# A change to a kernel

A Trainium2 kernel in raw Bass. Each change is traced through the code before it is run; then its result is given, and at the end why.

## The inputs

From the reference program:

~~~python
kernel_name = 'mk_cond_resid_d1_seqx_r2_0a40cd'
_drawn_inputs = setup_inputs
def setup_inputs(seed: int=0):
    np.random.seed(seed)
    _w = jnp.asarray
    def _rec_inputs():
        import jax
        import jax.numpy as jnp
        _rk = jax.random.key(seed)
        x = -0.000125 + 0.9999 * jax.random.normal(jax.random.fold_in(_rk, 1), (8, 512, 512), jnp.float32)
        _lenS = 512 - jax.random.randint(jax.random.fold_in(_rk, 7), (8,), 0, max(1, 512 // 4) + 1, jnp.int32)
        _lenS2 = 512 - jax.random.randint(jax.random.fold_in(_rk, 8), (8,), 0, max(1, 512 // 4) + 1, jnp.int32)
        cond_1024 = -0.00493535 + 1.00056 * jax.random.normal(jax.random.fold_in(_rk, 11), (8, 512), jnp.float32)
        return (x, cond_1024)
    x, cond_1024 = _rec_inputs()
    def _L0_cond_setup():
        import jax, jax.numpy as jnp
        import numpy as np
        INPUT_DIM = 512
        LATENT_DIM = 512
        key = jax.random.key(seed)
        ks = jax.random.split(key, 8)
        B, T = (64, 256)
        concat_dim = INPUT_DIM + LATENT_DIM
        s = lambda fan_in: 1.0 / np.sqrt(fan_in)
        return {'x': jax.random.normal(ks[0], (B, T, INPUT_DIM), dtype=jnp.float32), 'h0': jax.random.normal(ks[1], (B, LATENT_DIM), dtype=jnp.float32), 'w_W': jax.random.uniform(ks[2], (concat_dim, 2 * LATENT_DIM), jnp.float32, -s(concat_dim), s(concat_dim)), 'w_b': jax.random.uniform(ks[3], (2 * LATENT_DIM,), jnp.float32, -s(concat_dim), s(concat_dim)), 'wx_W': jax.random.uniform(ks[4], (INPUT_DIM, LATENT_DIM), jnp.float32, -s(INPUT_DIM), s(INPUT_DIM)), 'wx_b': jax.random.uniform(ks[5], (LATENT_DIM,), jnp.float32, -s(INPUT_DIM), s(INPUT_DIM)), 'wh_W': jax.random.uniform(ks[6], (LATENT_DIM, LATENT_DIM), jnp.float32, -s(LATENT_DIM), s(LATENT_DIM)), 'wh_b': jax.random.uniform(ks[7], (LATENT_DIM,), jnp.float32, -s(LATENT_DIM), s(LATENT_DIM))}
    _L0_cond_all = _L0_cond_setup()
    _L0_cond_in = {k: v for k, v in _L0_cond_all.items() if k in ('w_W', 'w_b', 'wx_W', 'wx_b', 'wh_W', 'wh_b')}
    del _L0_cond_all
    return {'x': x, 'cond_1024': cond_1024, 'L0_cond_w_W': _L0_cond_in['w_W'], 'L0_cond_w_b': _L0_cond_in['w_b'], 'L0_cond_wx_W': _L0_cond_in['wx_W'], 'L0_cond_wx_b': _L0_cond_in['wx_b'], 'L0_cond_wh_W': _L0_cond_in['wh_W'], 'L0_cond_wh_b': _L0_cond_in['wh_b']}
def setup_inputs(seed=0):
    import zlib
    import numpy as np
    out = dict(_drawn_inputs(seed))
    spreads = {}
    factors = {'L0_cond_w_b': 25.789, 'L0_cond_wx_b': 2.765, 'L0_cond_wh_b': 5.617}
    for name, (base, spread) in spreads.items():
        noise = np.random.default_rng([zlib.crc32(name.encode()), seed]).standard_normal(out[name].shape)
        drawn = base * np.exp(spread * noise) if base else spread * noise
        out[name] = jnp.asarray(drawn.astype(out[name].dtype))
    for name, factor in factors.items():
        out[name] = (out[name] * factor).astype(out[name].dtype)
    return out
~~~

## The kernel

This version passes the check below. Lines that stand in the diff are not repeated here, as marked.

~~~python
import concourse.bass as bass
from concourse import mybir
from contextlib import ExitStack
F32 = mybir.dt.float32
ALU = mybir.AluOpType
# ... lines 6 to 15 stand in the diff
    STEPS = 16
# ... lines 17 to 35 stand in the diff
    HALF = REGION + 2
    ctx = ExitStack()
    with ctx:
        def sb(name, shape, dt=F32):
            return ctx.enter_context(nc.sbuf_tensor(name, shape, dt))
        def sem(name):
            return ctx.enter_context(nc.semaphore(name))
# ... lines 43 to 108 stand in the diff
        def held(eng, value):
            return value if isinstance(value, int) else eng.snap(value)
        @block.sync
        def _(sp):
# ... lines 113 to 285 stand in the diff
                dve.wait_ge(z_ready[o], nxt)
# ... lines 287 to 369 stand in the diff
    from concourse.bass_utils import run_bass_kernel_spmd
    x, cond = np.asarray(x), np.asarray(cond_1024)
    w_W, wx_W, wh_W = np.asarray(L0_cond_w_W), np.asarray(L0_cond_wx_W), np.asarray(L0_cond_wh_W)
    w_b, wx_b, wh_b = np.asarray(L0_cond_w_b), np.asarray(L0_cond_wx_b), np.asarray(L0_cond_wh_b)
# ... lines 374 to 405 stand in the diff
    return np.ascontiguousarray(got.reshape(B, T, D))
~~~

## The check

Each version is built for the chip and then run in the instruction-level simulator with its race detector on. The run must end, and the outputs must be finite and agree with the reference within bounds. A version can fail by a data race, a semaphore race, a deadlock, NaN or inf, wrong values, a read of memory that it has not written, or a refusal by the build. The simulator fills memory that was never written with NaN and refuses most reads of bytes that still belong to an earlier tile.

## Change 1, to the kernel above

~~~diff
--- before.py
+++ after.py
@@ -6,10 +6,9 @@
 ACT = mybir.ActivationFunctionType
 P = 128
 Q = 32
-def build(nc, x, h0, w_h, w_x, b_x, b_h, out):
+def build(nc, x, h0, w_h, w_x, b_x, b_h, x_rows, out):
     KC, T, B = x.shape[1], x.shape[2], x.shape[3]
     GATES = 3
-    R, M, Z = range(GATES)
     HALVES = 2
     HC = KC // HALVES
     HB = HC * B
@@ -17,19 +16,22 @@
     RING = 4
     BLOCKS = T // STEPS
     TOK = STEPS * B
-    UNITS = HALVES * GATES * HC
-    S = STEPS - 1
     TILES = P // Q
-    COLS = GATES * P
-    x_list = [(u, k) for u in range(UNITS) for k in range(KC)]
-    X_EACH = len(x_list) // STEPS
-    X_UNITS = RING * X_EACH // KC
-    X_ENDS = [[u for u, k in x_list[X_EACH * s:X_EACH * (s + 1)] if k == KC - 1] for s in range(STEPS)]
-    RM_A = (0, P, 0)
-    RMZ_B = (P, P + P // 2, 1)
-    Z_A = (2 * P + P // 2, P // 2, 2)
-    GROUP_BANKS = 3
-    WX_PARTS = 6
+    GROUPS = T // RING
+    GT = RING * B
+    PER_BLOCK = STEPS // RING
+    SLOTS = 2
+    W = HC * Q
+    COLS = HALVES * GATES * W
+    RM_AT = [0, 4 * W]
+    Z_AT = [2 * W, 3 * W]
+    M_AT = [0, 5 * W]
+    M = [0, 1]
+    R = [1, 0]
+    RM_BANK = [0, 2]
+    Z_BANK = [1, 3]
+    X_BANK = 4
+    ROWS = Q // B
     PAIR = 2
     TRI = 3
     REGION = HB * TRI
@@ -43,66 +45,58 @@
         def halves(name):
             return [sem(f"{name}{o}") for o in range(HALVES)]
         x_sb = sb("x_sb", [P, KC, T * B])
-        x_next = sb("x_next", [P, RING, KC, TOK])
-        wx_step = sb("wx_step", [P, RING, X_EACH, P])
-        wx = sb("wx", [P, UNITS, KC, P])
+        x_grp = sb("x_grp", [P, KC, GT])
+        wx = sb("wx", [P, KC, TILES, COLS])
         wh = sb("wh", [P, KC, TILES, COLS])
-        bias_x = sb("bias_x", [P, UNITS])
-        bias_h = sb("bias_h", [P, KC])
-        xg = sb("xg", [P, 2, STEPS, UNITS, B])
+        bias_x = sb("bias_x", [P, COLS])
+        xs = sb("xs", [P, COLS])
+        xs_biased = sb("xs_biased", [P, COLS])
+        ahead = sb("ahead", [P, SLOTS, RING, COLS])
         h_0 = sb("h_0", [P, KC, B])
         h = sb("h", [P, RING, HALVES, HALF])
         y = sb("y", [P, 2, KC, STEPS, B])
-        turned = sb("turned", [P, HALVES, GATES, HC, Q])
-        add = sb("add", [P, 2, HALVES, GATES, HB, PAIR])
-        pre_r = sb("pre_r", [P, HALVES, HB])
-        pre_z = sb("pre_z", [P, HALVES, HB])
+        turned_rm = sb("turned_rm", [P, HALVES, ROWS // PAIR, 2, HB, PAIR])
+        turned_z = sb("turned_z", [P, HALVES, HC, Q])
         m_by = sb("m_by", [P, HALVES, HB, PAIR])
         m_pre = sb("m_pre", [P, HALVES, HB, PAIR])
         h_by = sb("h_by", [P, HALVES, HB, TRI])
         warm = sb("warm", [P, KC])
         ps = ctx.enter_context(nc.psum_tensor("ps", [P, 8, 512], F32))
-        X_BANK = 4
         def h_of(s, k):
             o, ci = divmod(k, HC)
             at = 1 + TRI * B * ci + 1
             return h[:, s % RING, o, at:at + TRI * (B - 1) + 1:TRI]
-        def product_of(o, g):
-            return turned[:, o, g, :, 0:B]
-        def x_of(par, o, g):
-            return add[:, par, o, g, :, 1].rearrange("p (c b) -> p c b", b=B)
-        bias_loaded = sem("bias_loaded")
-        h0_loaded = sem("h0_loaded")
-        wh_loaded = sem("wh_loaded")
-        wx_loaded = [sem(f"wx_loaded{i}") for i in range(WX_PARTS)]
         x0_loaded = sem("x0_loaded")
         x_loaded = sem("x_loaded")
-        x_next_loaded = [sem(f"x_next_loaded{r}") for r in range(RING)]
-        wx_step_loaded = [sem(f"wx_step_loaded{r}") for r in range(RING)]
+        x_grp_loaded = [sem(f"x_grp_loaded{k}") for k in range(KC)]
+        wx_loaded = [sem(f"wx_loaded{k}") for k in range(KC)]
+        wh_loaded = sem("wh_loaded")
+        bias_x_loaded = sem("bias_x_loaded")
+        bias_h_loaded = sem("bias_h_loaded")
+        h0_loaded = sem("h0_loaded")
         y_stored = sem("y_stored")
+        x_left = sem("x_left")
+        ahead_loaded = [sem(f"ahead_loaded{i}") for i in range(SLOTS)]
+        LANDED = 2 * TILES * 16
         start_h = sem("start_h")
-        ps_cleared = sem("ps_cleared")
         constants = sem("constants")
-        rm_a_done = sem("rm_a_done")
-        z_a_done = sem("z_a_done")
-        rmz_b_done = sem("rmz_b_done")
-        rm_a_turned = sem("rm_a_turned")
-        z_a_turned = sem("z_a_turned")
-        rm_b_turned = sem("rm_b_turned")
-        z_b_turned = sem("z_b_turned")
+        ahead_cleared = sem("ahead_cleared")
+        bits_set = sem("bits_set")
+        rm_done = halves("rm_done")
+        z_done = halves("z_done")
+        rm_turned = halves("rm_turned")
+        z_turned = halves("z_turned")
         x_product = sem("x_product")
-        x_used = [sem(f"x_used{r}") for r in range(RING - 1)]
-        r_summed = halves("r_summed")
-        z_summed = halves("z_summed")
+        x_used = [sem(f"x_used{k}") for k in range(KC)]
+        x_taken = sem("x_taken")
+        x_biased = sem("x_biased")
+        rm_ahead = halves("rm_ahead")
+        z_ahead = halves("z_ahead")
         r_ready = halves("r_ready")
         z_ready = halves("z_ready")
         m_pre_ready = halves("m_pre_ready")
         tanh_ready = halves("tanh_ready")
         h_ready = halves("h_ready")
-        x_placed = sem("x_placed")
-        hm_ready = halves("hm_ready")
-        xg_ready = sem("xg_ready")
-        xg_turned = sem("xg_turned")
         y_added = sem("y_added")
         y_taken = sem("y_taken")
         block = ctx.enter_context(nc.Block())
@@ -113,173 +107,197 @@
             sp.sem_inc(y_stored, 2 * 16)
             x_flat = x.rearrange("p c t b -> p c (t b)")
             out_flat = out.rearrange("p c t b -> p c (t b)")
-            wx_flat = w_x.rearrange("p u k n -> p (u k) n")
+            def load_x_grp(k, cols):
+                sp.dma_start(x_grp[:, k], x_flat[:, k, cols]).then_inc(x_grp_loaded[k], 16)
+            def put_ahead(slot, turn):
+                sp.dma_start(x_rows, xs_biased[:, :]).then_inc(x_left, 16)
+                sp.wait_ge(x_left, turn)
+                of = x_rows.rearrange("(j t b) n -> j b t n", t=RING, b=B)
+                for j in range(TILES):
+                    at = Q * j
+                    sp.dma_start(ahead[at:at + B, slot, :, W:COLS - W], of[j, :, :, W:COLS - W])\
+                        .then_inc(ahead_loaded[slot], 16)
+                    sp.dma_start(ahead[at + B:at + 2 * B, slot], of[j]).then_inc(ahead_loaded[slot], 16)
             sp.dma_start(x_sb[:, :, 0:TOK], x_flat[:, :, 0:TOK]).then_inc(x0_loaded, 16)
-            for i in range(WX_PARTS):
-                us = slice(i * UNITS // WX_PARTS, (i + 1) * UNITS // WX_PARTS)
-                sp.dma_start(wx[:, us], w_x[:, us]).then_inc(wx_loaded[i], 16)
-                if i == 0:
-                    sp.dma_start(bias_x[:, :], b_x).then_inc(bias_loaded, 16)
-                    sp.dma_start(bias_h[:, :], b_h).then_inc(bias_loaded, 16)
-                    sp.dma_start(h_0[:, :, :], h0).then_inc(h0_loaded, 16)
+            for k in range(KC):
+                sp.dma_start(wx[:, k], w_x[:, k]).then_inc(wx_loaded[k], 16)
+            sp.dma_start(bias_x[:, :], b_x).then_inc(bias_x_loaded, 16)
+            sp.wait_ge(ahead_cleared, 1)
+            for j in range(TILES):
+                for o in range(HALVES):
+                    to = ahead[Q * j:Q * j + B].rearrange("p s t n -> p (s t) n")
+                    sp.dma_start(to[:, :, M_AT[o]:M_AT[o] + W], b_h[j, o]).then_inc(bias_h_loaded, 16)
+            sp.dma_start(h_0[:, :, :], h0).then_inc(h0_loaded, 16)
             for k in range(KC):
                 sp.dma_start(wh[:, k], w_h[:, k]).then_inc(wh_loaded, 16)
-            def load_wx(s):
-                sp.dma_start(wx_step[:, s % RING], wx_flat[:, s * X_EACH:(s + 1) * X_EACH])\
-                    .then_inc(wx_step_loaded[s % RING], 16)
-            for r in range(RING):
-                load_wx(r)
-                sp.dma_start(x_next[:, r], x_flat[:, :, TOK:2 * TOK]).then_inc(x_next_loaded[r], 16)
+            for k in range(KC):
+                load_x_grp(k, slice(2 * GT, 3 * GT))
             sp.dma_start(x_sb[:, :, TOK:2 * TOK], x_flat[:, :, TOK:2 * TOK]).then_inc(x_loaded, 16)
+            for g in range(2):
+                sp.wait_ge(x_biased, g + 1)
+                put_ahead(g, (g + 1) * 16)
             with sp.Fori(0, BLOCKS) as i:
-                after = sp.snap((i + 2) % BLOCKS)
-                cols = bass.ds(sp.snap(after * TOK), TOK)
+                cols = bass.ds(sp.snap((i + 2) % BLOCKS * TOK), TOK)
                 sp.wait_ge(x_loaded, sp.snap(i * 16 + 16))
                 sp.dma_start(x_sb[:, :, cols], x_flat[:, :, cols]).then_inc(x_loaded, 16)
-                for s in range(STEPS):
-                    if s % RING == 0:
-                        turn = sp.snap(i * (STEPS // RING) + (s // RING + 1))
-                    if s % RING < RING - 1:
-                        sp.wait_ge(x_used[s % RING], turn)
-                    else:
-                        sp.wait_ge(x_product, sp.snap(i * UNITS + (s // RING + 1) * X_UNITS + UNITS))
-                    load_wx((s + RING) % STEPS)
-                    if s >= STEPS - RING:
-                        sp.dma_start(x_next[:, s % RING], x_flat[:, :, cols]).then_inc(x_next_loaded[s % RING], 16)
+                for g in range(PER_BLOCK):
+                    turn = sp.snap(i * PER_BLOCK + (g + 1))
+                    grp_cols = bass.ds(sp.snap((i * PER_BLOCK + (g + 3)) % GROUPS * GT), GT)
+                    for k in range(KC):
+                        sp.wait_ge(x_used[k], turn)
+                        load_x_grp(k, grp_cols)
+                    sp.wait_ge(x_biased, sp.snap(i * PER_BLOCK + (g + 3)))
+                    put_ahead(g % SLOTS, sp.snap((i * PER_BLOCK + (g + 3)) * 16))
                 sp.wait_ge(y_added, sp.snap(i * STEPS + 2 * STEPS))
                 sp.sem_inc(y_taken, 1)
                 sp.dma_start(out_flat[:, :, bass.ds(sp.snap(i * TOK), TOK)],
                              y[:, bass.ds(sp.snap(i % 2), 1)].rearrange("p a c t b -> p (a c) (t b)"))\
                     .then_inc(y_stored, 16)
             sp.wait_ge(x_loaded, (BLOCKS + 1) * 16)
-            for r in range(RING):
-                sp.wait_ge(wx_step_loaded[r], (T // RING + 1) * 16)
-                sp.wait_ge(x_next_loaded[r], (BLOCKS + 1) * 16)
+            for k in range(KC):
+                sp.wait_ge(x_grp_loaded[k], (GROUPS + 1) * 16)
+            for slot in range(SLOTS):
+                sp.wait_ge(ahead_loaded[slot], (GROUPS // SLOTS + 1) * LANDED)
             sp.wait_ge(y_stored, 16 * (BLOCKS + 2))
         @block.tensor
         def _(pe):
-            def x_product_of(u, k, w, moving):
+            def x_products(k, stands):
                 for j in range(TILES):
-                    at = slice(Q * j, Q * (j + 1))
-                    mm = pe.matmul(ps[at, X_BANK + u % X_UNITS, 0:TOK], w[:, at], moving,
+                    mm = pe.matmul(ps[Q * j:Q * (j + 1), X_BANK, 0:COLS], stands, wx[:, k, j, :],
                                    start=(k == 0), stop=(k == KC - 1), tile_position=(0, Q * j))
-                if k == KC - 1:
-                    mm.then_inc(x_product, 1)
                 return mm
-            def first_x_products():
-                for u, k in x_list:
-                    if k == 0 and u >= X_UNITS:
-                        pe.wait_ge(xg_ready, u - X_UNITS + 1)
-                    if k == 0 and u * WX_PARTS % UNITS == 0:
-                        pe.wait_ge(wx_loaded[u * WX_PARTS // UNITS], 16)
-                    x_product_of(u, k, wx[:, u, k, :], x_sb[:, k, 0:TOK])
-            def x_products(i, s):
-                pe.wait_ge(wx_step_loaded[s], held(pe, i * 16 + 16))
-                pe.wait_ge(x_next_loaded[s], held(pe, (i // (STEPS // RING)) * 16 + 16))
-                for n in range(X_EACH):
-                    u, k = divmod(s * X_EACH + n, KC)
-                    if k == 0:
-                        pe.wait_ge(xg_ready, held(pe, i * X_UNITS + (UNITS - X_UNITS + u + 1)))
-                    last = x_product_of(u, k, wx_step[:, s, n, :], x_next[:, s, k, :])
-                if s < RING - 1:
-                    last.then_inc(x_used[s], 1)
-            def products(group, half, s):
-                at, cols, bank = group
+            def products(bank, at, cols, half, s):
                 for k in range(half * HC, (half + 1) * HC):
                     for j in range(TILES):
                         mm = pe.matmul(ps[Q * j:Q * j + B, bank, 0:cols], h_of(s - 1, k),
-                                       wh[:, k, j, at:at + cols], start=(k == 0), stop=(k == KC - 1),
-                                       tile_position=(0, Q * j))
+                                       wh[:, k, j, at:at + cols], start=False, stop=(k == KC - 1),
+                                       skip_group_check=True, tile_position=(0, Q * j))
                 return mm
-            def step(t0, s):
-                nxt = held(pe, t0 + (s + 1))
-                pe.wait_ge(h_ready[0], nxt)
-                products(RM_A, 0, s)
-                pe.wait_ge(z_b_turned, nxt)
-                products(RMZ_B, 0, s)
-                pe.wait_ge(h_ready[1], nxt)
-                products(RM_A, 1, s).then_inc(rm_a_done, 1)
-                products(Z_A, 0, s)
-                products(Z_A, 1, s).then_inc(z_a_done, 1)
-                products(RMZ_B, 1, s).then_inc(rmz_b_done, 1)
+            def rm(o, half, s):
+                return products(RM_BANK[o], RM_AT[o], 2 * W, half, s)
+            def z(o, half, s):
+                return products(Z_BANK[o], Z_AT[o], W, half, s)
+            pe.wait_ge(start_h, 1)
+            pe.wait_ge(wx_loaded[0], 16)
+            for o in range(HALVES):
+                for bank, cols in ((RM_BANK[o], 2 * W), (Z_BANK[o], W)):
+                    for j in range(TILES):
+                        mm = pe.matmul(ps[Q * j:Q * (j + 1), bank, 0:cols], h[:, 0, 0, 0:Q], wx[:, 0, j, 0:cols],
+                                       start=True, stop=True, tile_position=(0, Q * j))
+            mm.then_inc(bits_set, 1)
             pe.wait_ge(x0_loaded, 16)
-            first_x_products()
+            for g in range(2):
+                if g:
+                    pe.wait_ge(x_taken, g)
+                for k in range(KC):
+                    if g == 0 and k:
+                        pe.wait_ge(wx_loaded[k], 16)
+                    last = x_products(k, x_sb[:, k, GT * g:GT * (g + 1)])
+                last.then_inc(x_product, 1)
             pe.wait_ge(wh_loaded, KC * 16)
-            pe.wait_ge(ps_cleared, 1)
-            with nc.Fori(0, T // RING, engines=(mybir.EngineType.PE,), hint_back_edge=True) as i:
+            pe.wait_ge(z_ahead[1], 1)
+            with nc.Fori(0, GROUPS, engines=(mybir.EngineType.PE,), hint_back_edge=True) as i:
                 t0 = pe.snap(i * RING)
                 for s in range(RING):
-                    step(t0, s)
-                    x_products(i, s)
+                    nxt = held(pe, t0 + (s + 1))
+                    pe.wait_ge(h_ready[0], nxt)
+                    rm(0, 0, s)
+                    if s == 0:
+                        loaded = held(pe, i * 16 + 16)
+                    pe.wait_ge(z_ahead[0], nxt)
+                    rm(1, 0, s)
+                    if s == 0:
+                        taken = held(pe, i + 2)
+                    z(0, 0, s)
+                    pe.wait_ge(h_ready[1], nxt)
+                    rm(0, 1, s).then_inc(rm_done[0], 1)
+                    z(0, 1, s).then_inc(z_done[0], 1)
+                    rm(1, 1, s).then_inc(rm_done[1], 1)
+                    z(1, 0, s)
+                    z(1, 1, s).then_inc(z_done[1], 1)
+                    pe.wait_ge(x_grp_loaded[s], loaded)
+                    if s == 0:
+                        pe.wait_ge(x_taken, taken)
+                    last = x_products(s, x_grp[:, s, :])
+                    last.then_inc(x_used[s], 1)
+                    if s == RING - 1:
+                        pe.sem_inc(x_product, 1)
         @block.scalar
         def _(act):
-            def empty(u, which, unit0):
-                act.wait_ge(bias_loaded, 2 * 16)
-                act.wait_ge(x_product, unit0 + (u + 1))
-                dst = xg[:, which, :, u, :].rearrange("p a t b -> p (a t) b")
-                act.activation(dst, ps[:, X_BANK + u % X_UNITS, 0:TOK].rearrange("p (t b) -> p t b", b=B),
-                               ACT.Identity, bias=bias_x[:, u:u + 1]).then_inc(xg_ready, 1)
-            def place_x(which, s):
-                dst = add[:, s % 2].rearrange("p o g i w -> p (o g i) w")[:, :, 1]
-                act.activation(dst, xg[:, which, s].rearrange("p a u b -> p (a u b)"), ACT.Copy).then_inc(x_placed, 1)
-            def reset(o, nxt):
-                act.wait_ge(r_summed[o], nxt)
-                act.activation(m_by[:, o, :, 1], pre_r[:, o, :], ACT.Sigmoid).then_inc(r_ready[o], 1)
-            def update(o, nxt):
-                act.wait_ge(z_summed[o], nxt)
-                act.activation(h_by[:, o, :, 2], pre_z[:, o, :], ACT.Sigmoid).then_inc(z_ready[o], 1)
-            def new(o, s, nxt):
-                act.wait_ge(m_pre_ready[o], nxt)
+            def put_rm(o, slot, t):
+                at = RM_AT[o]
+                act.activation(ps[:, RM_BANK[o], 0:2 * W], ahead[:, slot, t, at:at + 2 * W], ACT.Copy)\
+                    .then_inc(rm_ahead[o], 1)
+            def put_z(o, slot, t):
+                at = Z_AT[o]
+                act.activation(ps[:, Z_BANK[o], 0:W], ahead[:, slot, t, at:at + W], ACT.Copy).then_inc(z_ahead[o], 1)
+            def take_x():
+                return act.activation(xs[:, :], ps[:, X_BANK, 0:COLS], ACT.Copy).then_inc(x_taken, 1)
+            def reset(o):
+                act.activation(m_by[:, o, :, 1], turned_rm[:, o, 0, R[o], :, 0], ACT.Sigmoid).then_inc(r_ready[o], 1)
+            def update(o):
+                act.activation(h_by[:, o, :, 2].rearrange("p (c b) -> p c b", b=B), turned_z[:, o, :, 0:B], ACT.Sigmoid)\
+                    .then_inc(z_ready[o], 1)
+            def new(o, s):
                 n_twice = h[:, (s - 1) % RING, o, 1:1 + REGION].rearrange("p (i w) -> p i w", w=TRI)[:, :, 0::2]
                 act.activation(n_twice, m_pre[:, o, :, 1].unsqueeze(2).to_broadcast([P, HB, 2]), ACT.Tanh)\
                     .then_inc(tanh_ready[o], 1)
-            def step(t0, s, this, other, unit0):
+            def step(i, t0, s):
                 nxt = held(act, t0 + (s + 1))
-                reset(0, nxt)
-                update(0, nxt)
-                new(0, s, nxt)
-                reset(1, nxt)
-                update(1, nxt)
-                new(1, s, nxt)
-                for u in X_ENDS[s]:
-                    empty(u, other, unit0)
-                if s < S:
-                    place_x(this, s + 1)
-                else:
-                    act.wait_ge(xg_ready, unit0 + UNITS)
-                    act.sem_inc(xg_turned, 1)
-                    place_x(other, 0)
-            act.wait_ge(bias_loaded, 2 * 16)
-            act.activation(warm[:, :], bias_h[:, :], ACT.Sigmoid)
-            for u in range(UNITS):
-                empty(u, slice(0, 1), 0)
-            act.wait_ge(xg_ready, UNITS)
-            place_x(slice(0, 1), 0)
+                slot, t = (s + 1) // RING % SLOTS, (s + 1) % RING
+                if t == 0:
+                    turn = held(act, (i * (PER_BLOCK // SLOTS) + ((s + 1) // RING // SLOTS + 1)) * LANDED)
+                act.wait_ge(rm_turned[0], nxt)
+                reset(0)
+                if t == 0:
+                    act.wait_ge(ahead_loaded[slot], turn)
+                put_rm(0, slot, t)
+                act.wait_ge(z_turned[0], nxt)
+                update(0)
+                act.wait_ge(m_pre_ready[0], nxt)
+                new(0, s)
+                act.wait_ge(rm_turned[1], nxt)
+                put_rm(1, slot, t)
+                reset(1)
+                put_z(0, slot, t)
+                act.wait_ge(z_turned[1], nxt)
+                put_z(1, slot, t)
+                update(1)
+                act.wait_ge(m_pre_ready[1], nxt)
+                new(1, s)
+                if s % RING == RING - 1:
+                    act.wait_ge(x_product, held(act, i * PER_BLOCK + (s // RING + 3)))
+                    act.wait_ge(x_biased, held(act, i * PER_BLOCK + (s // RING + 2)))
+                    take_x()
+            act.wait_ge(h0_loaded, 16)
+            act.activation(warm[:, :], h_0[:, :, 0], ACT.Sigmoid)
+            for g in range(2):
+                act.wait_ge(x_product, g + 1)
+                if g:
+                    act.wait_ge(x_biased, g)
+                take_x()
+            act.wait_ge(bits_set, 1)
+            act.wait_ge(bias_h_loaded, HALVES * TILES * 16)
+            act.wait_ge(ahead_loaded[0], LANDED)
+            for o in range(HALVES):
+                put_rm(o, 0, 0)
+                put_z(o, 0, 0)
             with nc.Fori(0, BLOCKS, engines=(mybir.EngineType.Activation,), hint_back_edge=True) as i:
                 t0 = act.snap(i * STEPS)
-                this = bass.ds(act.snap(i % 2), 1)
-                other = bass.ds(act.snap((i + 1) % 2), 1)
-                unit0 = act.snap(i * UNITS + UNITS)
                 for s in range(STEPS):
-                    step(t0, s, this, other, unit0)
+                    step(i, t0, s)
         @block.vector
         def _(dve):
-            def turn(bank, at, o, g0, g1):
-                cols = (g1 - g0) * HC * Q
-                return dve.transpose(turned[:, o, g0:g1].rearrange("p g c q -> p (g c) q"),
-                                     ps[:, bank, at:at + cols].rearrange("p (c q) -> p c q", q=Q))
-            def sum_r(o, par, nxt):
-                dve.tensor_tensor(pre_r[:, o].rearrange("p (c b) -> p c b", b=B), product_of(o, R), x_of(par, o, R),
-                                  ALU.add).then_inc(r_summed[o], 1)
-            def sum_z(o, par, nxt):
-                dve.tensor_tensor(pre_z[:, o].rearrange("p (c b) -> p c b", b=B), product_of(o, Z), x_of(par, o, Z),
-                                  ALU.add).then_inc(z_summed[o], 1)
-            def mix_m(o, par, nxt):
+            def turn_rm(o):
+                return dve.transpose(turned_rm[:, o].rearrange("p r g (c b) w -> p (g c) r w b", b=B),
+                                     ps[:, RM_BANK[o], 0:2 * W].rearrange("p (c q) -> p c q", q=Q))
+            def turn_z(o):
+                return dve.transpose(turned_z[:, o], ps[:, Z_BANK[o], 0:W].rearrange("p (c q) -> p c q", q=Q))
+            def mix_m(o, nxt):
                 dve.wait_ge(r_ready[o], nxt)
-                dve.wait_ge(hm_ready[o], nxt)
                 dve.tensor_tensor_scan(m_pre[:, o].rearrange("p i w -> p (i w)"),
                                        m_by[:, o].rearrange("p i w -> p (i w)"),
-                                       add[:, par, o, M].rearrange("p i w -> p (i w)"), 0.0, ALU.mult, ALU.add)\
+                                       turned_rm[:, o, 0, M[o]].rearrange("p i w -> p (i w)"), 0.0, ALU.mult, ALU.add)\
                     .then_inc(m_pre_ready[o], 1)
             def mix_h(o, s, nxt):
                 dve.wait_ge(tanh_ready[o], nxt)
@@ -287,83 +305,74 @@
                 dve.tensor_tensor_scan(h[:, s % RING, o, 0:REGION], h_by[:, o].rearrange("p i w -> p (i w)"),
                                        h[:, (s - 1) % RING, o, 1:1 + REGION], 0.0, ALU.mult, ALU.add)\
                     .then_inc(h_ready[o], 1)
-            def step(t0, i, s):
+            def step(t0, s):
                 nxt = held(dve, t0 + (s + 1))
-                par = s % 2
+                dve.wait_ge(rm_done[0], nxt)
                 if s % RING == 0:
                     dve.wait_ge(y_added, held(dve, t0 + (s + STEPS)))
-                dve.wait_ge(rm_a_done, nxt)
-                turn(0, 0, 0, R, Z).then_inc(rm_a_turned, 1)
-                dve.wait_ge(rm_a_turned, nxt)
-                dve.wait_ge(x_placed, nxt)
-                sum_r(0, par, nxt)
-                dve.wait_ge(z_a_done, nxt)
-                turn(2, 0, 0, Z, GATES).then_inc(z_a_turned, 1)
-                dve.wait_ge(z_a_turned, nxt)
-                sum_z(0, par, nxt)
-                mix_m(0, par, nxt)
-                dve.wait_ge(rmz_b_done, nxt)
-                turn(1, 0, 1, R, Z).then_inc(rm_b_turned, 1)
+                turn_rm(0).then_inc(rm_turned[0], 1)
+                dve.wait_ge(z_done[0], nxt)
+                turn_z(0).then_inc(z_turned[0], 1)
+                mix_m(0, nxt)
+                dve.wait_ge(rm_done[1], nxt)
+                turn_rm(1).then_inc(rm_turned[1], 1)
                 mix_h(0, s, nxt)
-                dve.wait_ge(rm_b_turned, nxt)
-                sum_r(1, par, nxt)
-                turn(1, P, 1, Z, GATES).then_inc(z_b_turned, 1)
-                dve.wait_ge(z_b_turned, held(dve, t0 + (s + 2)))
-                sum_z(1, par, nxt)
-                mix_m(1, par, nxt)
+                dve.wait_ge(z_done[1], nxt)
+                turn_z(1).then_inc(z_turned[1], 1)
+                mix_m(1, nxt)
                 mix_h(1, s, nxt)
-            dve.sem_inc(z_b_turned, 1)
-            dve.memset(ps[:, 0:GROUP_BANKS, :], 0.0).then_inc(ps_cleared, 1)
+            dve.memset(h[:, :, :, :], 0.0).then_inc(start_h, 1)
             dve.memset(m_by[:, :, :, :], 0.0).then_inc(constants, 1)
             dve.memset(h_by[:, :, :, :], 0.0).then_inc(constants, 1)
-            dve.memset(h[:, :, :, :], 0.0).then_inc(start_h, 1)
             dve.wait_ge(constants, 2)
             dve.memset(h_by[:, :, :, 1], -1.0).then_inc(constants, 1)
             dve.wait_ge(constants, 3)
-            dve.wait_ge(ps_cleared, 1)
             dve.wait_ge(h0_loaded, 16)
             dve.wait_ge(start_h, 1)
+            dve.wait_ge(bits_set, 1)
             for o in range(HALVES):
                 for ci in range(HC):
-                    start = dve.tensor_copy(h_of(S, HC * o + ci), h_0[:, HC * o + ci, :])
+                    start = dve.tensor_copy(h_of(RING - 1, HC * o + ci), h_0[:, HC * o + ci, :])
                     start.then_inc(h_ready[o] if ci == HC - 1 else start_h, 1)
             dve.wait_ge(start_h, 1 + HALVES)
             with nc.Fori(0, BLOCKS, engines=(mybir.EngineType.DVE,), hint_back_edge=True) as i:
                 t0 = dve.snap(i * STEPS)
                 for s in range(STEPS):
-                    step(t0, i, s)
+                    step(t0, s)
         @block.gpsimd
         def _(pool):
-            def hidden(o, par, nxt):
-                pool.wait_ge(rm_b_turned if o else rm_a_turned, nxt)
-                pool.tensor_tensor(add[:, par, o, M, :, 0].rearrange("p (c b) -> p c b", b=B), product_of(o, M),
-                                   bias_h[:, HC * o:HC * (o + 1)].unsqueeze(2).to_broadcast([P, HC, B]), ALU.add)\
-                    .then_inc(hm_ready[o], 1)
+            def add_bias():
+                pool.tensor_tensor(xs_biased[:, :], xs[:, :], bias_x[:, :], ALU.add).then_inc(x_biased, 1)
             def add_x(s, t0, which, after):
                 if s == 0:
                     pool.wait_ge(y_stored, held(pool, t0 + 16))
+                pool.wait_ge(h_ready[1], after)
                 pool.wait_ge(h_ready[0], after)
-                pool.wait_ge(h_ready[1], after)
-                at = s * B
-                cols = slice(t0 * B + at, t0 * B + at + B) if isinstance(t0, int) else bass.ds(t0 * B + at, B)
+                xs_of = x_sb[:, :, bass.ds(t0 * B + B * s, B)].rearrange("p (o c) b -> p o c b", c=HC)
                 hs = h[:, s % RING, :, 1:1 + REGION].rearrange("p o (c b w) -> p o c b w", b=B, w=TRI)[:, :, :, :, 1]
                 pool.tensor_tensor(y[:, which, :, s, :].rearrange("p a (o c) b -> p (a o) c b", c=HC),
-                                   x_sb[:, :, cols].rearrange("p (o c) b -> p o c b", c=HC), hs, ALU.add)\
-                    .then_inc(y_added, 1)
-            def step(t0, s, which):
-                nxt = held(pool, t0 + (s + 1))
-                for o in range(HALVES):
-                    hidden(o, s % 2, nxt)
-                add_x(s, t0, which, held(pool, t0 + (s + 2)))
+                                   xs_of, hs, ALU.add).then_inc(y_added, 1)
             pool.sem_inc(y_added, STEPS)
-            pool.wait_ge(bias_loaded, 2 * 16)
+            pool.memset(ahead[:, :, :, :], 0.0).then_inc(ahead_cleared, 1)
+            pool.wait_ge(bias_x_loaded, 16)
             pool.wait_ge(x0_loaded, 16)
+            for g in range(2):
+                pool.wait_ge(x_taken, g + 1)
+                if g:
+                    pool.wait_ge(ahead_loaded[0], LANDED)
+                add_bias()
             with nc.Fori(0, BLOCKS, engines=(mybir.EngineType.Pool,), hint_back_edge=True) as i:
                 t0 = pool.snap(i * STEPS)
                 which = bass.ds(pool.snap(i % 2), 1)
                 pool.wait_ge(x_loaded, pool.snap(i * 16 + 16))
                 for s in range(STEPS):
-                    step(t0, s, which)
+                    add_x(s, t0, which, held(pool, t0 + (s + 2)))
+                    if s % RING == RING - 1:
+                        g = s // RING
+                        pool.wait_ge(x_taken, held(pool, i * PER_BLOCK + (g + 3)))
+                        pool.wait_ge(ahead_loaded[(g + 1) % SLOTS],
+                                     held(pool, (i * (PER_BLOCK // SLOTS) + ((g + 1) // SLOTS + 1)) * LANDED))
+                        add_bias()
 def kernel(x, cond_1024, L0_cond_w_W, L0_cond_w_b, L0_cond_wx_W, L0_cond_wx_b, L0_cond_wh_W, L0_cond_wh_b):
     import numpy as np
     import concourse.bacc as bacc
@@ -374,32 +383,37 @@
     B, T, D = x.shape
     KC = D // P
     J = P // Q
+    G = 4
     def by_partition(a, axis):
         a = np.moveaxis(a, axis, 0)
         a = a.reshape(J, KC, Q, *a.shape[1:]).swapaxes(1, 2)
         return a.reshape(P, KC, *a.shape[3:])
     def gates(rz, m):
-        return [rz[..., 0:D], m, rz[..., D:2 * D]]
+        return [m, rz[..., 0:D], rz[..., D:2 * D]]
+    def by_tile(a):
+        n = a.ndim - 2
+        a = a.reshape(*a.shape[:-1], J, 2, KC // 2, Q)
+        halves = (a[..., 0, :, :], np.flip(a, n)[..., 1, :, :])
+        a = np.stack(halves, n + 2)
+        a = a.transpose(*range(n), n + 1, n + 2, n, n + 3, n + 4)
+        return a.reshape(*a.shape[:n + 1], 3 * P)
     rows_h = by_partition(np.stack(gates(w_W[D:], wh_W), 1), 0)
     rows_x = by_partition(np.stack(gates(w_W[:D], wx_W), 1), 0)
-    to_h = rows_h.reshape(P, KC, 3, J, 2, KC // 2, Q).transpose(0, 1, 3, 2, 4, 5, 6)
-    rm_a, rmz_b = to_h[:, :, :, 0:2, 0], to_h[:, :, :, :, 1]
-    z_a = to_h[:, :, :, 2, 0]
-    h_cols = np.concatenate([a.reshape(P, KC, J, -1) for a in (rm_a, rmz_b, z_a)], 3)
+    b_x = by_tile(np.stack(gates(w_b, wx_b), 0))
+    b_h = wh_b.reshape(J, 2, KC // 2 * Q)
     arrays = {
         "x": np.ascontiguousarray(by_partition(x, 2).transpose(0, 1, 3, 2)),
         "h0": np.ascontiguousarray(by_partition(cond, 1)),
-        "w_h": np.ascontiguousarray(h_cols),
-        "w_x": np.ascontiguousarray(rows_x.reshape(P, KC, 3, J, 2, KC // 2, Q).transpose(0, 4, 2, 5, 1, 3, 6)
-                                    .reshape(P, 3 * KC, KC, P)),
-        "b_x": np.ascontiguousarray(by_partition(np.stack(gates(w_b, wx_b), 1), 0).reshape(P, 2, KC // 2, 3)
-                                    .transpose(0, 1, 3, 2).reshape(P, 3 * KC)),
-        "b_h": np.ascontiguousarray(by_partition(wh_b, 0)),
+        "w_h": np.ascontiguousarray(by_tile(rows_h)),
+        "w_x": np.ascontiguousarray(by_tile(rows_x)),
+        "b_x": np.ascontiguousarray(np.repeat(b_x, Q, 0)),
+        "b_h": np.ascontiguousarray(np.broadcast_to(b_h[:, :, None, None], (J, 2, B, 2 * G, KC // 2 * Q))),
     }
     nc = bacc.Bacc("TRN2", target_bir_lowering=False, num_devices=1)
     args = {n: nc.dram_tensor(f"in_{n}", a.shape, F32, kind="ExternalInput").ap() for n, a in arrays.items()}
     out = nc.dram_tensor("out_h", (P, KC, T, B), F32, kind="ExternalOutput").ap()
-    build(nc, out=out, **args)
+    x_rows = nc.dram_tensor("x_rows", (P, 3 * P), F32).ap()
+    build(nc, x_rows=x_rows, out=out, **args)
     r = run_bass_kernel_spmd(nc, [{f"in_{n}": a for n, a in arrays.items()}], core_ids=[0])
     got = r.results[0]["out_h"]
     got = got.reshape(J, Q, KC, T, B).transpose(4, 3, 0, 2, 1)
~~~

### Trace

1. Hunks in order.
 - Constants: x gates become grouped by 4 steps (GT=32, GROUPS=128). W=64, COLS=384, banks 0/2 for r,m, 1/3 for z, 4 for x.
 - Buffers: `x_grp`, `xs`, `xs_biased`, `ahead`, `turned_rm`, `turned_z` and DRAM `x_rows` are new; `add`, `xg`, `pre_*` go. Semaphores are renamed to match.
 - Sync: `put_ahead` goes through DRAM; `b_h` lands in `ahead`.
 - Tensor: bit-setting matmuls, `start=False` products, x products with the tokens stationary, and `pe.sem_inc(x_product, 1)`.
 - Scalar: `put_rm`/`put_z` seed PSUM; `take_x` empties bank 4.
 - Vector: 4-block transposes with a rearranged output; no sums.
 - GpSimd: `add_bias`, `add_x`.
 - Host: `by_tile`, repeated biases, `x_rows`.

2. Do the columns agree? `by_tile` gives half 0 as m,r,z at 0,64,128. The flip gives half 1 as z,r,m at 192,256,320. RM_AT=[0,256], Z_AT=[128,192], M_AT=[0,320], M=[0,1] and R=[1,0] match, and `b_x` has the same order, repeated over 32 rows.

3. Rows. Token (t,b) of tile j is row 32j+8t+b of `xs`, and `"(j t b) n -> j b t n"` matches. Rows 0..7 of a quadrant get columns 64..319 plus `b_h` in the m columns; rows 8..15 get all the x columns; rows 16..31 stay zero from the memset. After the transpose, q = 16r+8w+b: w=0 carries the h product plus `b_h`, w=1 the x part. With m_by=[0,r] the scan yields hm, then r*hm+xm. The values are right.

4. Does `start=False` add onto ACT's seed? The Trainium skill's PSUM page says that only TensorE changes the written bits, and that a matmul without `first_mm` adds where the bit is set. The opening matmuls with `start=True` cover 32 rows of each quadrant, columns 0..127 of banks 0 and 2, and 0..63 of banks 1 and 3. No later start touches those banks. ACT waits `bits_set` first. The operands are zeroed `h` and loaded `wx[:, 0]`, so they are finite. This closes.

5. Seeds against products. `h_ready[0]` for step s comes after `new(0)` of step s-1, which follows `put_rm(0)`. `z_ahead[0]` starts at 1 and reaches t0+s+1 by step s, and `put_rm(1)` precedes `put_z(0)`. `h_ready[1]` follows `new(1)`, which follows `put_z(1)`. Each seed write waits for `rm_turned` or `z_turned`. Banks 0..3 close.

6. Slots of `ahead`. One put is 8 DMAs, so LANDED=128. ACT at s=3 waits (2i+1)*128 on slot 1, and at s=15 it waits (2i+3)*128 on slot 0. Group 4 at i=0 is slot 0's third put, which agrees. Refill of the slot of group n waits `x_biased` n+3, which needs `x_taken` n+3, and that `take_x` comes after step 4n+3, past the slot's last read in step 4n+2. The total is 130 puts, 65 per slot, and the closing wait is 65*128. This closes.

7. DRAM `x_rows`: SP waits `x_left` at (n+3)*16 before it reads back. The next write follows `x_biased`, for which GpSimd first waited until the previous put had fully landed. That wait protects both `xs_biased` and `x_rows`.

8. `x_grp[k]`: PE at trip i waits 16(i+1), and the reload waits `x_used[k]` at n+1, attached to the matmul. The last closing wait, 129*16, equals 1+128 loads. This closes.

9. Bank 4. Initially `last.then_inc(x_product, 1)` twice gives 2. PE then waits `x_taken` i+2 before the next group starts. Trip 0 ends at x_product 3, and ACT at step 3 waits for 0+0+3. Middle trip 60 (block 15, s=3): 60+0+3=63 against 2+61=63. Last: 130 against 130. No deadlock by count.

10. What does the value in step 9 prove inside the loop? The lines are `last.then_inc(x_used[s], 1)` and then, at s=3, a bare `pe.sem_inc(x_product, 1)`, with no wait between them. ACT next runs `act.wait_ge(x_product, ...)` and `take_x()`, which reads `ps[:, X_BANK, 0:COLS]`. The PSUM page says that a semaphore increment on a sequencer-only instruction waits only for dispatch of earlier matmuls, so it can fire with them in flight. The increment on the matmul itself goes to `x_used[3]`, which ACT never waits on.

11. Does another chain order them? ACT's other wait is `x_biased` n+2, which concerns the previous group. `m_pre_ready[1]` of step 4n+3 depends on `z_done[1]`, issued before `x_products(3, ...)`. `x_used[3]` reaches only SP, which loads `x_grp`; that does not feed this `take_x`. PE's next step waits `h_ready`, which proves nothing about its matmuls to ACT. So the 4 matmuls of k=3 into bank 4 and ACT's read of it are unordered, from trip 0 on. The former code put the increment of `x_product` on the matmul.

12. Remaining places. `turned_rm` reuse: `reset` and `mix_m` finish before the next turn through the `h_ready` chain. `y_added` is awaited at s%4==0 before `h` slots are reused. The transpose output has four free dimensions (4,2,2,8), with (g c) mergeable at stride 16; the Trainium skill gives a 4-D layout for operands and does not say more on the transpose. SBUF growth is small, as `wx_step`, `x_next` and `xg` leave.

13. Weighing: values, slots and counts hold. The one open point is step 10, a PE write and an ACT read of bank 4 joined only by a sequencer increment. Timing may leave the values right, yet a race detector should report it in the first trip. The doubt is whether the simulator treats that increment as following the matmuls. The forecast is a data race on PSUM bank 4.

Verdict before the run: it fails with a data race (chance of passing: 40 in 100).

### Result

The version failed with a data race.

~~~text
PsumBankConflict: PSUM bank conflict (core 0): Activation READ(ps) and the earlier PE WRITE(ps) both use PSUM bank 4, partitions 0-31, and nothing orders them: the earlier instruction is PE instruction #317 and engine Activation is only synchronized with PE instructions through #316.
Prior Instruction I-682 :  PE Matmult wait:S[x_grp_loaded3]>=R[PE_tmp_454] out=[dt.float32@ps_set+2048:[[4096, 32], [1, 384]]] in=[dt.float32@wx_set+4608:[[6144, 128], [1, 384]], dt.float32@x_grp_set+96:[[128, 128], [1, 32]]] start_tensor_calc=False stop_tensor_calc=True tile_size=(128, 32) tile_position=(0, 0) 
Current Instruction I-800 : ACT Activation wait:S[x_biased]>=R[Activation_tmp_797] out=[dt.float32@xs_set:[[384, 128], [1, 384]]] in=[dt.float32@ps_set+2048:[[4096, 128], [1, 384]], 0, 1, 0] func=ActivationFunctionType.Copy  update:S[x_taken]++1
~~~

## Trying a fix

Step 10 found it. PE #317 is I-682, a k=3 matmul that waits on `x_grp_loaded3` and writes bank 4; I-800 is the `take_x` read, synchronized only through #316. The bare `pe.sem_inc(x_product, 1)` does not vouch for the completion of that matmul, so the fix puts that increment on the group's last matmul.

~~~diff
--- before.py
+++ after.py
@@ -88,5 +88,5 @@
         z_turned = halves("z_turned")
         x_product = sem("x_product")
-        x_used = [sem(f"x_used{k}") for k in range(KC)]
+        x_used = [sem(f"x_used{k}") for k in range(KC - 1)]
         x_taken = sem("x_taken")
         x_biased = sem("x_biased")
@@ -143,9 +143,13 @@
                 for g in range(PER_BLOCK):
                     turn = sp.snap(i * PER_BLOCK + (g + 1))
+                    group_turn = sp.snap(i * PER_BLOCK + (g + 3))
                     grp_cols = bass.ds(sp.snap((i * PER_BLOCK + (g + 3)) % GROUPS * GT), GT)
                     for k in range(KC):
-                        sp.wait_ge(x_used[k], turn)
+                        if k < KC - 1:
+                            sp.wait_ge(x_used[k], turn)
+                        else:
+                            sp.wait_ge(x_product, group_turn)
                         load_x_grp(k, grp_cols)
-                    sp.wait_ge(x_biased, sp.snap(i * PER_BLOCK + (g + 3)))
+                    sp.wait_ge(x_biased, group_turn)
                     put_ahead(g % SLOTS, sp.snap((i * PER_BLOCK + (g + 3)) * 16))
                 sp.wait_ge(y_added, sp.snap(i * STEPS + 2 * STEPS))
@@ -220,7 +224,5 @@
                         pe.wait_ge(x_taken, taken)
                     last = x_products(s, x_grp[:, s, :])
-                    last.then_inc(x_used[s], 1)
-                    if s == RING - 1:
-                        pe.sem_inc(x_product, 1)
+                    last.then_inc(x_used[s] if s < RING - 1 else x_product, 1)
         @block.scalar
         def _(act):
~~~

The last k=3 matmul now raises `x_product` on completion, so `take_x` follows every write of its group. SP reuses that signal before reloading `x_grp[3]`: two opening increments plus group n's one make n+3, which is `group_turn`, and the last value stays 130. Each matmul keeps one increment. No new wait cycle appears, because SP waited for the same matmul before. What remains is a later race or a value fault that the first stop hid. Chance of passing: 83 in 100.

The patched version passed the check.

The run confirms that `x_product` on the group's last k=3 matmul orders `take_x` after the writes to bank 4, and that the moved SP wait neither deadlocks nor races; the patched version was not run on a chip. The patch cures the fault and keeps the whole change: SP still waits for the same matmul before it reloads `x_grp[3]`, so no overlap is given up. `group_turn` only reuses one value for two waits.

## Why change 1 failed

The deciding rule is on the Trainium skill's PSUM page: a sequencer-only increment waits for dispatch of earlier matmuls, not for their completion. Before the change `mm.then_inc(x_product, 1)` stood on the k == KC - 1 matmul. Matmuls complete in program order, so one increment on the last covers all four. A chip would be exposed too: the same page gives error 1004 and mostly wrong reads for a collision, and a read ahead of the write takes an incomplete sum.

The trace in hindsight. The cause is the one forecast. Step 10 decided it by separating the increment on the matmul from the bare `pe.sem_inc`, and step 11 shut the other chains from PE to ACT; both hold. Step 12 is wrong on one side point: SBUF use does not grow. By the printed shapes it falls by about 11 KB per partition, since `x_next`, `wx_step` and `xg` free 26 KB and `ahead`, the largest new buffer, takes 12 KB. Step 5's claim that `put_rm(1)` precedes `put_z(0)`, and its claim that each seed write waits for `rm_turned` or `z_turned`, hold only inside the loop. The opening seeds run `put_z(0)` before `put_rm(1)` and wait for `bits_set` instead, and `pe.wait_ge(z_ahead[1], 1)` before PE's loop covers all four of them, so its conclusion stands.

Recounted: `x_product` 3, 63 and 130 on both sides in step 9, 65 puts per slot in step 6, and four matmuls in step 11. The failing run settles step 13's doubt: the simulator does not treat the bare increment as following the matmuls. The pass of the patched version also supports, in the simulator, the seeding in step 4 and the slot counts in step 6. Step 12 left the transpose's operand limit open and formed no SBUF total; the pass settles both for the build.

To carry over. Where a change moves a semaphore increment off an engine instruction to a separate `sem_inc` on the same queue, with neither a wait that covers the instruction nor a drain between the two, check whether each engine that waits on it has another wait that proves the instruction complete; matching counts do not show it.
